# Interleaving of the two norms, edge scores and weight splits across the ScalarE, TensorE and VectorE streams, with early activation-table loads

A Trainium2 kernel in raw Bass, reviewed for correctness before it was run.

## The reference

~~~python
import numpy as np
import jax
import jax.numpy as jnp
def _softmax(x, axis=-1):
    return jax.nn.softmax(x, axis=axis)
def _gelu(x):
    return jax.nn.gelu(x, approximate=True)
def _silu(x):
    return jax.nn.silu(x)
def _sigmoid(x):
    return jax.nn.sigmoid(x)
def _layernorm(x, axis=-1, eps=1e-05):
    m = jnp.mean(x, axis=axis, keepdims=True)
    v = jnp.var(x, axis=axis, keepdims=True)
    return (x - m) / jnp.sqrt(v + eps)
def _scatter_add(tgt, idx, src, axis=0):
    return tgt.at[idx].add(src)
def _segment_sum(src, seg, n):
    return jax.ops.segment_sum(src, seg, n)
kernel_name = 'mk_adj_preln_d2_adj_r2_8a39d0'
def setup_inputs(seed: int=0):
    np.random.seed(seed)
    _w = jnp.asarray
    def _rec_inputs():
        import jax
        import jax.numpy as jnp
        _gk = jax.random.key(seed)
        x = -0.0002928 + 1 * jax.random.normal(jax.random.fold_in(_gk, 1), (32, 256, 256), jnp.float32)
        _a = jax.random.bernoulli(jax.random.fold_in(_gk, 2), 0.0625, (32, 256, 256))
        _a = jnp.logical_or(_a, jnp.swapaxes(_a, -1, -2))
        _a = jnp.logical_or(_a, jnp.eye(256, dtype=bool))
        adj = _a.astype(jnp.int32)
        return (x, adj)
    x, adj = _rec_inputs()
    def _L0_gnn_setup():
        import jax, jax.numpy as jnp
        import numpy as np
        L = 3
        D = 256
        B, N = (8, 512)
        EPS = 1e-05
        def layernorm(x, gamma, beta):
            mu = jnp.mean(x, axis=-1, keepdims=True)
            var = jnp.var(x, axis=-1, keepdims=True)
            return (x - mu) * jax.lax.rsqrt(var + EPS) * gamma + beta
        key = jax.random.key(seed)
        ks = jax.random.split(key, 12)
        s = 1.0 / np.sqrt(D)
        node_features = jax.random.normal(ks[0], (B, N, D), dtype=jnp.float32)
        adjacency_matrix = jax.random.randint(ks[1], (B, N, N), 0, 2, dtype=jnp.int32)
        return {'node_features': node_features, 'adjacency_matrix': adjacency_matrix, 'attn_w': jax.random.normal(ks[2], (L, 2 * D), dtype=jnp.float32) * (1.0 / np.sqrt(2 * D)), 'attn_b': jax.random.normal(ks[3], (L,), dtype=jnp.float32) * 0.01, 'W1': jax.random.normal(ks[4], (L, D, 4 * D), dtype=jnp.float32) * s, 'b1': jnp.zeros((L, 4 * D), dtype=jnp.float32), 'W2': jax.random.normal(ks[5], (L, 4 * D, D), dtype=jnp.float32) * (1.0 / np.sqrt(4 * D)), 'b2': jnp.zeros((L, D), dtype=jnp.float32), 'g1': jnp.ones((L, D), dtype=jnp.float32), 'beta1': jnp.zeros((L, D), dtype=jnp.float32), 'g2': jnp.ones((L, D), dtype=jnp.float32), 'beta2': jnp.zeros((L, D), dtype=jnp.float32)}
    _L0_gnn_all = _L0_gnn_setup()
    _L0_gnn_in = {k: v for k, v in _L0_gnn_all.items() if k in ('attn_w', 'attn_b', 'W1', 'b1', 'W2', 'b2', 'g1', 'beta1', 'g2', 'beta2')}
    del _L0_gnn_all
    def _L1_gnn_setup():
        import jax, jax.numpy as jnp
        import numpy as np
        ALPHA = 0.2
        K_NUM = 16
        NEG_INF = -9000000000000000.0
        key = jax.random.key(seed)
        k1, k2, k3, k4 = jax.random.split(key, 4)
        B, N, F_in, F_out = (4, 1024, 256, 256)
        h = jax.random.normal(k1, (B, N, F_in), dtype=jnp.float32)
        adj = jax.random.randint(k2, (B, N, N), 0, 2, dtype=jnp.int32)
        def xavier(k, shape, gain=1.414):
            fan_in, fan_out = (shape[0], shape[1])
            bound = gain * np.sqrt(6.0 / (fan_in + fan_out))
            return jax.random.uniform(k, shape, jnp.float32, -bound, bound)
        W = xavier(k3, (F_in, F_out))
        a = xavier(k4, (2 * F_out, 1))
        return {'h': h, 'adj': adj, 'W': W, 'a': a}
    _L1_gnn_all = _L1_gnn_setup()
    _L1_gnn_in = {k: v for k, v in _L1_gnn_all.items() if k in ('W', 'a')}
    del _L1_gnn_all
    return {'x': x, 'adj': adj, 'L0_gnn_attn_w': _L0_gnn_in['attn_w'], 'L0_gnn_attn_b': _L0_gnn_in['attn_b'], 'L0_gnn_W1': _L0_gnn_in['W1'], 'L0_gnn_b1': _L0_gnn_in['b1'], 'L0_gnn_W2': _L0_gnn_in['W2'], 'L0_gnn_b2': _L0_gnn_in['b2'], 'L0_gnn_g1': _L0_gnn_in['g1'], 'L0_gnn_beta1': _L0_gnn_in['beta1'], 'L0_gnn_g2': _L0_gnn_in['g2'], 'L0_gnn_beta2': _L0_gnn_in['beta2'], 'L1_gnn_W': _L1_gnn_in['W'], 'L1_gnn_a': _L1_gnn_in['a']}
def reference(x, adj, L0_gnn_attn_w, L0_gnn_attn_b, L0_gnn_W1, L0_gnn_b1, L0_gnn_W2, L0_gnn_b2, L0_gnn_g1, L0_gnn_beta1, L0_gnn_g2, L0_gnn_beta2, L1_gnn_W, L1_gnn_a):
    import jax
    import jax.numpy as jnp
    def _L0_gnn_ref(node_features, adjacency_matrix, attn_w, attn_b, W1, b1, W2, b2, g1, beta1, g2, beta2):
        import jax, jax.numpy as jnp
        import numpy as np
        L = 3
        D = 256
        B, N = (8, 512)
        EPS = 1e-05
        def layernorm(x, gamma, beta):
            mu = jnp.mean(x, axis=-1, keepdims=True)
            var = jnp.var(x, axis=-1, keepdims=True)
            return (x - mu) * jax.lax.rsqrt(var + EPS) * gamma + beta
        n = adjacency_matrix.shape[-1]
        mask = adjacency_matrix.astype(jnp.float32) + jnp.eye(n, dtype=jnp.float32) > 0
        x = node_features
        d = x.shape[-1]
        for l in range(attn_w.shape[0]):
            si = x @ attn_w[l, :d]
            sj = x @ attn_w[l, d:]
            scores = si[:, :, None] + sj[:, None, :] + attn_b[l]
            scores = jnp.where(scores >= 0, scores, 0.2 * scores)
            scores = jnp.where(mask, scores, -jnp.inf)
            attn = jax.nn.softmax(scores, axis=-1)
            agg = jnp.einsum('bij,bjd->bid', attn, x)
            h = layernorm(x + agg, g1[l], beta1[l])
            ff = jax.nn.gelu(h @ W1[l] + b1[l], approximate=False) @ W2[l] + b2[l]
            x = layernorm(h + ff, g2[l], beta2[l])
        return x
    def _L1_gnn_ref(h, adj, W, a):
        import jax, jax.numpy as jnp
        import numpy as np
        ALPHA = 0.2
        K_NUM = 16
        NEG_INF = -9000000000000000.0
        F_out = W.shape[1]
        Wh = jnp.einsum('bnf,fo->bno', h, W)
        a1, a2 = (a[:F_out, 0], a[F_out:, 0])
        e_src = Wh @ a1
        e_dst = Wh @ a2
        e = e_src[:, :, None] + e_dst[:, None, :]
        e = jnp.where(e > 0, e, ALPHA * e)
        e = jnp.where(adj > 0, e, NEG_INF)
        attention = jax.nn.softmax(e, axis=2)
        topk_vals = jax.lax.top_k(attention, K_NUM)[0]
        kth = topk_vals[:, :, -1:]
        attention = jnp.where(attention < kth, 0.0, attention)
        h_prime = jnp.einsum('bij,bjo->bio', attention, Wh)
        return jax.nn.elu(h_prime)
    h = jnp.maximum(_layernorm(x, axis=-1), 0.0)
    x = x + _L0_gnn_ref(h, adj, L0_gnn_attn_w, L0_gnn_attn_b, L0_gnn_W1, L0_gnn_b1, L0_gnn_W2, L0_gnn_b2, L0_gnn_g1, L0_gnn_beta1, L0_gnn_g2, L0_gnn_beta2)
    h = jnp.maximum(_layernorm(x, axis=-1), 0.0)
    x = x + _L1_gnn_ref(h, adj, L1_gnn_W, L1_gnn_a)
    return x
_drawn_inputs = setup_inputs
def setup_inputs(seed=0):
    import zlib
    import numpy as np
    out = dict(_drawn_inputs(seed))
    spreads = {'L0_gnn_b1': (0.0, 0.1),
     'L0_gnn_b2': (0.0, 0.1),
     'L0_gnn_g1': (1.0, 0.2),
     'L0_gnn_beta1': (0.0, 0.1),
     'L0_gnn_g2': (1.0, 0.2),
     'L0_gnn_beta2': (0.0, 0.1)}
    factors = {'L0_gnn_attn_b': 180.025}
    for name, (base, spread) in spreads.items():
        noise = np.random.default_rng([zlib.crc32(name.encode()), seed]).standard_normal(out[name].shape)
        drawn = base * np.exp(spread * noise) if base else spread * noise
        out[name] = jnp.asarray(drawn.astype(out[name].dtype))
    for name, factor in factors.items():
        out[name] = (out[name] * factor).astype(out[name].dtype)
    return out
~~~

## The kernel before

This version passed the check below.

Parts that the change does not touch are left out, as marked.

~~~python
import concourse.bass as bass
from concourse import mybir
from contextlib import ExitStack
def gnn_adjacency_kernel(nc, x, adj, vectors, attn_b, w1, b1, w2, w_out, a_out, neg_mask, out):
    F32 = mybir.dt.float32
    F32R = mybir.dt.float32r
    BF16 = mybir.dt.bfloat16
    I32 = mybir.dt.int32
    ALU = mybir.AluOpType
    ACT = mybir.ActivationFunctionType
    AX = mybir.AxisListType
    P = 128
    BATCH, N, D = x.shape
    LAYERS, HIDDEN = w1.shape[0], w1.shape[2]
    GRAPHS = 2
    GROUPS = BATCH // GRAPHS
    NB = N // P
    KB = D // P
    TILES = GRAPHS * NB
    FB = HIDDEN // P
    TOK = TILES * P
    UNITS = LAYERS * GROUPS
    EPS = 1e-5
    SLOPE = 0.2
    TOP = 16
    DMA = 16
    VEC = ("w_src", "w_dst", "gamma1", "beta1", "b2", "gamma2", "beta2")
    NV = len(VEC)
# ... lines 29 to 34 left out
    with ctx:
        def sb(name, shape, dt):
            return ctx.enter_context(nc.sbuf_tensor(name, shape, dt))
        def sem(name):
            return ctx.enter_context(nc.semaphore(name))
        state = sb("state", [P, GROUPS, TILES, D], F32)
        w1_hi = sb("w1_hi", [P, KB, HIDDEN], F32R)
        w1_lo = sb("w1_lo", [P, KB, HIDDEN], F32R)
        w2_hi = sb("w2_hi", [P, FB, D], F32R)
        w2_lo = sb("w2_lo", [P, FB, D], F32R)
        w_raw = sb("w_raw", [P, 2, 1024], F32)
        vec = sb("vec", [P, LAYERS, NV, D], F32)
        mask = sb("mask", [P, 2, TILES, N], BF16)
        prob = sb("prob", [P, TILES, N], F32)
# ... lines 49 to 56 left out
        g_raw = sb("g_raw", [P, 2, TOK], F32)
        gt_hi = sb("gt_hi", [P, FB, TOK], F32R)
        gt_lo = sb("gt_lo", [P, FB, TOK], F32R)
        ident = sb("ident", [P, P], F32)
        ident_r = sb("ident_r", [P, P], F32R)
        neg_diag = sb("neg_diag", [P, P], BF16)
        b1_col = sb("b1_col", [P, LAYERS * FB], F32)
        ab_col = sb("ab_col", [P, LAYERS], F32)
        src_dst = sb("src_dst", [P, 2, TILES], F32)
        src_b = sb("src_b", [P, TILES], F32)
        dst_hi = sb("dst_hi", [P, TILES], F32R)
        dst_lo = sb("dst_lo", [P, TILES], F32R)
        neg_max = sb("neg_max", [P, TILES], F32)
        row_sum = sb("row_sum", [P, TILES], F32)
        row_inv = sb("row_inv", [P, TILES], F32)
        neg_inv = sb("neg_inv", [P, TILES], F32)
        stats = sb("stats", [P, TILES, 6], F32)
        mean_var = sb("mean_var", [P, TILES, 2], F32)
        var_eps = sb("var_eps", [P, TILES], F32)
        rstd = sb("rstd", [P, TILES], F32)
        minus_half = sb("minus_half", [P, TILES], F32)
        top8 = sb("top8", [P, TILES, 8], F32)
        next8 = sb("next8", [P, TILES, 8], F32)
        mask_dram = nc.dram_tensor("mask_store", [GROUPS, P, TILES * N], BF16, kind="Internal").ap()
        z_ps = ctx.enter_context(nc.psum_tensor("z_ps", [P, 2, TOK], F32))
        y_ps = ctx.enter_context(nc.psum_tensor("y_ps", [P, TILES, D], F32))
        s_ps = ctx.enter_context(nc.psum_tensor("s_ps", [P, TILES, D], F32))
        t_ps = ctx.enter_context(nc.psum_tensor("t_ps", [P, 2, TOK], F32))
        wh_hi = [gt_hi[:, 2 * i:2 * i + 2, :].rearrange("p f (c d) -> p (f c) d", d=D)
                 for i in range(2)]
        wh_lo = [gt_lo[:, 2 * i:2 * i + 2, :].rearrange("p f (c d) -> p (f c) d", d=D)
                 for i in range(2)]
        elu = [vec[:, 1 + i, 0:TILES, :] for i in range(2)]
        wh_unused = vec[:, 0, 2:2 + TILES, :].bitcast(BF16).rearrange("p c (s n) -> p c s n", s=2)
        agg_ps = z_ps[:, :, :].rearrange("p b (c d) -> p (b c) d", d=D)
        wo_hi, wo_lo = w1_hi[:, 0, :], w1_lo[:, 0, :]
        const_loaded = sem("const_loaded")
        const_set = sem("const_set")
        ident_set = sem("ident_set")
        x_loaded = [sem(f"x_loaded{i}") for i in range(2)]
        adj_loaded = [sem(f"adj_loaded{i}") for i in range(2)]
        adj_eye = sem("adj_eye")
        mask_made = sem("mask_made")
        mask_stored = sem("mask_stored")
        in_normed = sem("in_normed")
        x_ready = sem("x_ready")
        w_loaded = [sem(f"w_loaded{i}") for i in range(2)]
        w_hi_done = sem("w_hi_done")
        w_split = sem("w_split")
        mask_loaded = sem("mask_loaded")
        node_scores = sem("node_scores")
# ... lines 108 to 138 left out
        g_split = sem("g_split")
        y_done = sem("y_done")
        res2_done = sem("res2_done")
        norm2_done = sem("norm2_done")
# ... lines 143 to 153 left out
        top8_done = sem("top8_done")
        replaced = sem("replaced")
        next8_done = sem("next8_done")
        kept_done = sem("kept_done")
        neg_part = sem("neg_part")
        pos_part = sem("pos_part")
        elu_exp = sem("elu_exp")
        elu_done = sem("elu_done")
        out_ready = sem("out_ready")
        out_stored = [sem(f"out_stored{i}") for i in range(2)]
        block = ctx.enter_context(nc.Block())
        def final_steps(eng, step):
            step(0, 0)
            with eng.Fori(0, GROUPS // 2 - 1) as i:
                step(2 * i + 1, 1)
                step(2 * i + 2, 0)
            step(GROUPS - 1, 1)
        def wait_alone(eng, semaphore, count):
            eng.wait_ge(semaphore, count)
            eng.nop(nofuse=True)
        CHUNKS = 4
        NORMS_IN = GROUPS
        def norm1_index(u):
            return NORMS_IN + (0 if isinstance(u, int) and u == 0 else 2 * u - 1)
        def norm2_index(t):
            last = isinstance(t, int) and t == UNITS - 1
            return NORMS_IN + 2 * t + (1 if last else 2)
        def norm3_index(d):
            return NORMS_IN + 2 * UNITS + d
        def weight_chunk(hi, k):
            w1_part, w2_part = (w1_hi, w2_hi) if hi else (w1_lo, w2_lo)
            if k < 2:
                return w1_part[:, k, :]
            return w2_part[:, (k - 2) * 4:(k - 1) * 4, :].rearrange("p f d -> p (f d)")
        @block.sync
        def _(sp):
            sp.dma_start(ident[:, :], neg_mask[:, 0:P]).then_inc(const_loaded, DMA)
            sp.dma_start(g_raw[:, 0, 0:P], neg_mask[:, P:2 * P]).then_inc(const_loaded, DMA)
            sp.dma_start(b1_col[:, :], b1).then_inc(const_loaded, DMA)
            sp.dma_start(ab_col[:, :], attn_b.partition_broadcast(P)).then_inc(const_loaded, DMA)
            sp.dma_start(vec[:, :, :, :].rearrange("p l v d -> p (l v d)"),
                         vectors.partition_broadcast(P)).then_inc(const_loaded, DMA)
            def load_group(g, slot):
# ... lines 197 to 207 left out
            load_group(1, 1)
            with sp.Fori(0, GROUPS // 2 - 1) as i:
                for slot in range(2):
                    g = 2 * i + slot
# ... lines 212 to 215 left out
            def load_mask(u):
                slot = u % 2
                g = u % GROUPS
                if not (isinstance(u, int) and u == 0):
                    wait_alone(sp, mask_loaded, DMA * u)
                if not (isinstance(u, int) and u < 2):
                    wait_alone(sp, scores_done, u - 1)
                sp.dma_start(mask[:, bass.ds(slot, 1), :, :].rearrange("p s c n -> p (s c n)"),
                             mask_dram[bass.ds(g, 1), :, :].rearrange("g p n -> (g p) n")
                             ).then_inc(mask_loaded, DMA)
            def load_weights(l, k):
                if k < 2:
                    src = w1[bass.ds(l, 1), k * P:(k + 1) * P, :].rearrange("l p n -> (l p) n")
                    dst = w_raw[:, k % 2, :]
                else:
                    f0 = (k - 2) * 4
                    src = w2[bass.ds(l, 1), f0 * P:(f0 + 4) * P, :].rearrange(
                        "l (f p) d -> p (l f) d", p=P)
                    dst = w_raw[:, k % 2, :].rearrange("p (f d) -> p f d", f=4)
                if not (isinstance(l, int) and l == 0 and k < 2):
                    wait_alone(sp, w_split, CHUNKS * l + k - 1)
                sp.dma_start(dst, src).then_inc(w_loaded[k % 2], DMA)
            def layer_loads(l, units):
                load_weights(l, 2)
                load_weights(l, 3)
                with sp.Fori(0, units) as g:
                    load_mask(l * GROUPS + g + 3)
            load_mask(0)
# ... lines 244 to 246 left out
            load_mask(2)
            with sp.Fori(0, LAYERS - 1) as l:
                layer_loads(l, GROUPS)
                load_weights(l + 1, 0)
                load_weights(l + 1, 1)
            layer_loads(LAYERS - 1, GROUPS - 3)
            wait_alone(sp, g_split, FB * UNITS)
            sp.dma_start(g_raw[:, 0, :].rearrange("p (k d) -> p k d", k=KB),
                         w_out.rearrange("(k p) d -> p k d", p=P)).then_inc(wo_loaded, DMA)
# ... lines 256 to 258 left out
            def load_again(d, slot):
                if isinstance(d, int) and d < 2:
                    wait_alone(sp, w_split, CHUNKS * LAYERS)
                    wait_alone(sp, res2_done, 2 * UNITS)
                else:
# ... lines 264 to 288 left out
        def _(pool):
# ... lines 290 to 320 left out
            def feed_scale(l, t):
# ... lines 322 to 326 left out
                nc.gpsimd.tensor_tensor(unit_state(t), unit_state(t), row(l, "beta2"), ALU.add
                                        ).then_inc(x_ready, 1)
            def step(l, t, l_next=None, l_after=None):
                if l_next is not None:
                    gather_scale(l_next, t + 1)
# ... lines 332 to 365 left out
            def final_step(k, p):
                last = isinstance(k, int) and k == GROUPS - 1
                if not last:
                    root(norm3_index(k + 1))
                    final_mask(k + 1, 1 - p, (k + 1) // 2)
                if not (isinstance(k, int) and k == 0):
                    add_result(k - 1, 1 - p)
                if not (isinstance(k, int) and k + 2 >= GROUPS):
                    add_input(k + 2, p, (k + 2) // 2)
            add_input(0, 0, 0)
# ... lines 376 to 378 left out
            final_step(0, 0)
            with pool.Fori(0, GROUPS // 2 - 2) as i:
                final_step(2 * i + 1, 1)
                final_step(2 * i + 2, 0)
# ... lines 383 to 387 left out
        def _(act):
            def unit_state(u):
                return state[:, bass.ds(u % GROUPS, 1), :, :].rearrange("p g c d -> p (g c d)")
            with act.Fori(0, GROUPS) as g:
                act.wait_ge(in_normed, g + 1)
                nc.scalar.activation(unit_state(g), unit_state(g), ACT.Relu).then_inc(x_ready, 1)
            def edge_scores(u):
                act.wait_ge(scores_done, u + 1)
                act.wait_ge(src_done, u + 1)
                if not (isinstance(u, int) and u == 0):
                    act.wait_ge(pt_done, u)
                for c in range(TILES):
                    ins = nc.scalar.activation(prob[:, c, :], s_ps[:, c, :], ACT.Identity,
                                               bias=src_b[:, c:c + 1])
                ins.then_inc(edges_done, 1)
            def exps(u):
                act.wait_ge(max_done, u + 1)
                for c in range(TILES):
                    ins = nc.scalar.activation(prob[:, c, :], prob[:, c, :], ACT.Exp,
                                               bias=neg_max[:, c:c + 1],
                                               accum_out=row_sum[:, c:c + 1])
                ins.then_inc(exp_done, 1)
            def transposed_hi(u):
                if not (isinstance(u, int) and u == 0):
                    act.wait_ge(agg_done, u)
                act.wait_ge(pt_done, u + 1)
                for b in range(GRAPHS):
                    nc.scalar.activation(pt_hi[:, b, :, :].rearrange("p j i -> p (j i)"),
                                         t_ps[:, b, :], ACT.Copy).then_inc(pt_hi_done, 1)
            def h_hi(v, func=ACT.Copy, base=0):
                if not base:
                    if not (isinstance(v, int) and v == 0):
                        act.wait_ge(z_done, FB * v)
                act.wait_ge(ht_done, v + base + 1)
                for k in range(KB):
                    nc.scalar.activation(ht_hi[:, k, :], t_ps[:, k, :], func).then_inc(ht_hi_done, 1)
            def gelu(l, t, f):
                act.wait_ge(z_done, FB * t + f + 1)
                if f >= 2:
                    act.wait_ge(g_split, FB * t + f - 1)
                nc.scalar.activation(g_raw[:, f % 2, :], z_ps[:, f % 2, :], ACT.Gelu,
                                     bias=b1_col[:, bass.ds(l * FB + f, 1)]).then_inc(g_done, 1)
                act.wait_ge(g_done, FB * t + f + 1)
                nc.scalar.activation(gt_hi[:, f, :], g_raw[:, f % 2, :], ACT.Copy
                                     ).then_inc(g_hi_done, 1)
            def split_weights(l):
                for k in range(CHUNKS):
                    act.wait_ge(w_loaded[k % 2], DMA * (2 * l + k // 2 + 1))
                    nc.scalar.activation(weight_chunk(True, k), w_raw[:, k % 2, :], ACT.Copy
                                         ).then_inc(w_hi_done, 1)
            def step(l, t, gathers=True, attends=True):
                for f in range(FB):
                    if f == 2 and gathers:
                        transposed_hi(t + 1)
                    gelu(l, t, f)
                if attends:
                    edge_scores(t + 2)
                    exps(t + 2)
                if gathers:
                    h_hi(t + 1)
            edge_scores(0)
            exps(0)
            transposed_hi(0)
            h_hi(0)
            edge_scores(1)
            exps(1)
            with act.Fori(0, LAYERS - 1) as l:
                split_weights(l)
                with act.Fori(0, GROUPS) as g:
                    step(l, l * GROUPS + g)
            last, t0 = LAYERS - 1, (LAYERS - 1) * GROUPS
            split_weights(last)
            with act.Fori(0, GROUPS - 2) as g:
                step(last, t0 + g)
            step(last, UNITS - 2, attends=False)
            step(last, UNITS - 1, gathers=False, attends=False)
            act.wait_ge(wo_loaded, 2 * DMA)
            nc.scalar.activation(wo_hi[:, 0:KB * D], g_raw[:, 0, :], ACT.Copy
                                 ).then_inc(wo_hi_done, 1)
            def project_hi(d, p):
                for b in range(2):
                    act.wait_ge(wh_done, 2 * d + b + 1)
                    nc.scalar.activation(wh_hi[p][:, 2 * b:2 * b + 2, :],
                                         y_ps[:, 2 * b:2 * b + 2, :], ACT.Copy
                                         ).then_inc(wh_hi_done, 1)
            def elu_parts(d, p):
                act.wait_ge(agg_done, UNITS + d + 1)
                act.wait_ge(neg_inv_done, d + 1)
                for c in range(TILES):
                    nc.scalar.activation(elu[p][:, c, :], agg_ps[:, c, :], ACT.Relu,
                                         scale=neg_inv[:, c:c + 1]).then_inc(neg_part, 1)
                for c in range(TILES):
                    ins = nc.scalar.activation(agg_ps[:, c, :], agg_ps[:, c, :], ACT.Relu,
                                               scale=row_inv[:, c:c + 1])
                ins.then_inc(pos_part, 1)
                act.wait_ge(neg_part, TILES * (d + 1))
                nc.scalar.activation(elu[p], elu[p], ACT.Exp, scale=-1.0).then_inc(elu_exp, 1)
            def final_step(k, p):
                more = not (isinstance(k, int) and k == GROUPS - 1)
                exps(UNITS + k)
                if more:
                    h_hi(k + 1, ACT.Relu, UNITS)
                if not (isinstance(k, int) and k == 0):
                    elu_parts(k - 1, 1 - p)
                if more:
# ... lines 493 to 498 left out
            edge_scores(UNITS)
            final_steps(act, final_step)
            act.wait_ge(out_ready, GROUPS - 2)
            elu_parts(GROUPS - 1, 1)
        @block.tensor
        def _(pe):
            def split_product(out_ap, pairs, first=True, last=True):
                for n, (l_hi, l_lo, r_hi, r_lo) in enumerate(pairs):
                    nc.tensor.matmul(out_ap, l_hi, r_hi, start=(first and n == 0), stop=False)
                    nc.tensor.matmul(out_ap, l_hi, r_lo, start=False, stop=False)
                    ins = nc.tensor.matmul(out_ap, l_lo, r_hi, start=False,
                                           stop=(last and n == len(pairs) - 1))
                return ins
            def scores(u, slot=None):
                if slot is None:
                    pe.wait_ge(mask_loaded, DMA * (u + 1))
                    slot = u % 2
                pe.wait_ge(dst_done, u + 1)
                for c in range(TILES):
                    first = c // NB * NB
                    nc.tensor.matmul(s_ps[:, c, :], neg_diag[:, :],
                                     mask[:, bass.ds(slot, 1), c, :].rearrange("p s n -> p (s n)"),
                                     start=True, stop=False)
                    for j in range(NB):
                        cols = s_ps[:, c, j * P:(j + 1) * P]
                        for part in (dst_hi, dst_lo):
                            ins = nc.tensor.matmul(
                                cols, part[:, first + j:first + j + 1].to_broadcast([P, P]),
                                ident_r[:, :], start=False,
                                stop=(part is dst_lo and j == NB - 1))
                ins.then_inc(scores_done, 1)
            def transpose_prob(u, ready):
                pe.wait_ge(ready[0], ready[1])
                for b in range(GRAPHS):
                    for j in range(NB):
                        for i in range(NB):
                            at = j * N + i * P
                            ins = nc.tensor.transpose(t_ps[:, b, at:at + P],
                                                      prob[:, b * NB + i, j * P:(j + 1) * P],
                                                      ident[:, :])
                ins.then_inc(pt_done, 1)
            def aggregate(u, to=s_ps, feat_hi=x_hi, feat_lo=x_lo):
                pe.wait_ge(pt_split, GRAPHS * (u + 1))
                pe.wait_ge(x_split, u + 1)
                for b in range(GRAPHS):
                    for i in range(NB):
# ... lines 545 to 550 left out
            def transpose_h(ready):
                pe.wait_ge(ready[0], ready[1])
                for k in range(KB):
                    for c in range(TILES):
                        ins = nc.tensor.transpose(t_ps[:, k, c * P:(c + 1) * P],
                                                  h[:, c, k * P:(k + 1) * P], ident[:, :])
                ins.then_inc(ht_done, 1)
            def expand(t, f):
                if f == 0:
                    pe.wait_ge(ht_split, KB * (t + 1))
                if f >= 2:
                    pe.wait_ge(g_done, FB * t + f - 1)
                at = slice(f * P, (f + 1) * P)
                split_product(z_ps[:, f % 2, :],
                              [(w1_hi[:, k, at], w1_lo[:, k, at], ht_hi[:, k, :], ht_lo[:, k, :])
                               for k in range(KB)]).then_inc(z_done, 1)
            def contract(t, c):
                at = slice(c * P, (c + 1) * P)
                for f in range(FB):
                    if c == 0:
                        pe.wait_ge(g_split, FB * t + f + 1)
                    pairs = [(gt_hi[:, f, at], gt_lo[:, f, at], w2_hi[:, f, :], w2_lo[:, f, :])]
                    ins = split_product(y_ps[:, c, :], pairs, f == 0, f == FB - 1)
                if c % 2:
                    ins.then_inc(y_done, 1)
            def step(t, gathers=True, attends=True):
                for f in range(FB):
                    if f == 2 and gathers:
                        transpose_prob(t + 1, (exp_done, t + 2))
                    if f == 4 and gathers:
                        aggregate(t + 1)
                    expand(t, f)
                if attends:
                    pe.wait_ge(res1_done, t + 2)
                    scores(t + 2)
                contract(t, 0)
                contract(t, 1)
                contract(t, 2)
                if gathers:
                    transpose_h((h_done, t + 2))
                contract(t, 3)
            pe.wait_ge(ident_set, 3)
            scores(0)
            transpose_prob(0, (exp_done, 1))
            aggregate(0)
            pe.wait_ge(pt_split, GRAPHS)
            transpose_h((h_done, 1))
            pe.wait_ge(res1_done, 1)
            scores(1)
            with pe.Fori(0, LAYERS - 1) as l:
                wait_alone(pe, w_split, CHUNKS * (l + 1))
                with pe.Fori(0, GROUPS) as g:
                    step(l * GROUPS + g)
            t0 = (LAYERS - 1) * GROUPS
            pe.wait_ge(w_split, CHUNKS * LAYERS)
            with pe.Fori(0, GROUPS - 2) as g:
                step(t0 + g)
            step(UNITS - 2, attends=False)
            step(UNITS - 1, gathers=False, attends=False)
            def project(d):
                pe.wait_ge(ht_split, KB * (UNITS + d + 1))
                if not (isinstance(d, int) and d == 0):
                    pe.wait_ge(dst_done, UNITS + d)
                    pe.wait_ge(x_split, UNITS + d)
                for c in range(TILES):
                    at = slice(c * P, (c + 1) * P)
                    ins = split_product(y_ps[:, c, :],
                                        [(ht_hi[:, k, at], ht_lo[:, k, at],
                                          wo_hi[:, k * D:(k + 1) * D],
                                          wo_lo[:, k * D:(k + 1) * D]) for k in range(KB)])
                    if c % 2:
                        ins.then_inc(wh_done, 1)
            def final_scores(d, p):
                pe.wait_ge(mask3_done, d + 1)
                scores(UNITS + d, p)
            def final_step(k, p):
                more = not (isinstance(k, int) and k == GROUPS - 1)
                if more:
                    pe.wait_ge(pt_split, GRAPHS * (UNITS + k))
                    transpose_h((norm3_done, k + 2))
                    project(k + 1)
                    pe.wait_ge(ht_split, KB * (UNITS + k + 2))
                transpose_prob(UNITS + k, (kept_done, k + 1))
                if more:
                    final_scores(k + 1, 1 - p)
                aggregate(UNITS + k, agg_ps, wh_hi[p], wh_lo[p])
            pe.wait_ge(wo_split, 1)
            transpose_h((norm3_done, 1))
            project(0)
            final_scores(0, 0)
            final_steps(pe, final_step)
        @block.vector
        def _(dve):
# ... lines 644 to 661 left out
            dve.wait_ge(const_loaded, 5 * DMA)
            nc.vector.tensor_copy(ident_r[:, :], ident[:, :]).then_inc(ident_set, 1)
            nc.vector.tensor_copy(neg_diag[:, :], g_raw[:, 0, 0:P]).then_inc(ident_set, 2)
            def enter(g, slot, k):
                dve.wait_ge(adj_loaded[slot], DMA * (k + 1))
                edges = h_bias[:, slot, :, :].bitcast(I32)
                for i in range(NB):
                    own = edges[:, i:TILES:NB, i * P:(i + 1) * P]
                    ins = nc.vector.tensor_tensor(own, own, ident[:, :].unsqueeze(1).to_broadcast(
                        [P, GRAPHS, P]), ALU.add)
                ins.then_inc(adj_eye, 1)
# ... lines 673 to 694 left out
            def node_scores_end(u, ins, bias):
# ... lines 696 to 698 left out
                if bias is None:
                    nc.vector.tensor_copy(src_b[:, :], src_dst[:, 0, :]).then_inc(src_done, 1)
                else:
                    nc.vector.tensor_scalar(src_b[:, :], src_dst[:, 0, :], bias, None, ALU.add
                                            ).then_inc(src_done, 1)
                dve.wait_ge(dst_hi_done, u + 1)
                nc.vector.tensor_tensor(dst_lo[:, :], src_dst[:, 1, :], dst_hi[:, :].bitcast(F32),
                                        ALU.subtract).then_inc(dst_done, 1)
            def layer_row(l, name):
                return vec[:, bass.ds(l, 1), VEC.index(name), :].rearrange("p l d -> p (l d)")
            def source_scores(l, u):
                dve.wait_ge(x_ready, u + 1)
                if not (isinstance(u, int) and u == 0):
                    dve.wait_ge(pt_done, u)
                node_products(lambda c: tile_state(u, c), 0, layer_row(l, "w_src"))
            def target_scores(l, u):
                ins = node_products(lambda c: tile_state(u, c), 1, layer_row(l, "w_dst"))
                node_scores_end(u, ins, ab_col[:, bass.ds(l, 1)])
# ... lines 717 to 720 left out
            def row_max(u):
# ... lines 722 to 724 left out
                dve.wait_ge(leaky_done, u + 1)
                nc.vector.tensor_reduce(neg_max[:, :], prob[:, :, :], AX.X, ALU.max, negate=True
                                        ).then_inc(max_done, 1)
            def transposed_low(u):
                for b in range(GRAPHS):
                    dve.wait_ge(pt_hi_done, GRAPHS * u + b + 1)
                    nc.vector.tensor_tensor(
                        pt_lo[:, b, :, :].rearrange("p j i -> p (j i)"), t_ps[:, b, :],
                        pt_hi[:, b, :, :].rearrange("p j i -> p (j i)").bitcast(F32),
                        ALU.subtract).then_inc(pt_split, 1)
            def invert(u):
                dve.wait_ge(exp_done, u + 1)
                nc.vector.reciprocal(row_inv[:, :], row_sum[:, :]).then_inc(inv_done, 1)
            def residual1(u):
                dve.wait_ge(agg_done, u + 1)
                dve.wait_ge(inv_done, u + 1)
                if not (isinstance(u, int) and u == 0):
                    dve.wait_ge(h_bias_done, u)
                    dve.wait_ge(ht_done, u)
# ... lines 744 to 747 left out
                ins.then_inc(res1_done, 1)
            def norm1_moments(u):
                wait_alone(dve, res1_done, u + 1)
                moments(norm1_index(u), lambda c: h[:, c, :])
            def norm1(u):
                normalise(norm1_index(u), lambda c: h[:, c, :], lambda c: h[:, c, :], norm1_done)
            def h_low(v):
                for k in range(KB):
                    dve.wait_ge(ht_hi_done, KB * v + k + 1)
                    nc.vector.tensor_tensor(ht_lo[:, k, :], t_ps[:, k, :],
                                            ht_hi[:, k, :].bitcast(F32), ALU.subtract
                                            ).then_inc(ht_split, 1)
            def feed_low(t, f):
                dve.wait_ge(g_hi_done, FB * t + f + 1)
                nc.vector.tensor_tensor(gt_lo[:, f, :], g_raw[:, f % 2, :],
                                        gt_hi[:, f, :].bitcast(F32), ALU.subtract
                                        ).then_inc(g_split, 1)
            def residual2(t, b):
                dve.wait_ge(y_done, 2 * t + b + 1)
                dve.wait_ge(h_bias_done, t + 1)
                rows = state[:, bass.ds(t % GROUPS, 1), 2 * b:2 * b + 2, :].rearrange(
                    "p g c d -> p (g c) d")
                hb = h_bias[:, bass.ds(t % 2, 1), 2 * b:2 * b + 2, :].rearrange(
                    "p s c d -> p (s c) d")
                nc.vector.tensor_tensor(rows, y_ps[:, 2 * b:2 * b + 2, :], hb, ALU.add
                                        ).then_inc(res2_done, 1)
            def norm2_moments(t):
                wait_alone(dve, res2_done, 2 * (t + 1))
                moments(norm2_index(t), lambda c: tile_state(t, c))
            def norm2(t):
                normalise(norm2_index(t), lambda c: tile_state(t, c), lambda c: tile_state(t, c),
                          norm2_done)
            def split_weights(l):
                for k in range(CHUNKS):
                    dve.wait_ge(w_hi_done, CHUNKS * l + k + 1)
                    nc.vector.tensor_tensor(weight_chunk(False, k), w_raw[:, k % 2, :],
                                            weight_chunk(True, k).bitcast(F32), ALU.subtract
                                            ).then_inc(w_split, 1)
            def step(t, gathers=True, l_after=None):
                for f in range(FB):
                    if gathers:
                        if f == 2:
                            transposed_low(t + 1)
                            invert(t + 1)
                        if f == 5:
                            residual1(t + 1)
                        if f == 6:
                            norm1_moments(t + 1)
                    if l_after is not None:
                        if f == 3:
                            source_scores(l_after, t + 2)
                        if f == 4:
                            target_scores(l_after, t + 2)
                    feed_low(t, f)
                if gathers:
                    norm1(t + 1)
                if l_after is not None:
                    row_max(t + 2)
                residual2(t, 0)
                if gathers:
                    h_low(t + 1)
                residual2(t, 1)
                norm2_moments(t)
                if l_after is not None:
                    x_low(t + 2)
                norm2(t)
            def attend(u):
                source_scores(0, u)
                target_scores(0, u)
                row_max(u)
                x_low(u)
            attend(0)
            transposed_low(0)
            invert(0)
            residual1(0)
            norm1_moments(0)
            norm1(0)
            h_low(0)
            attend(1)
            with dve.Fori(0, LAYERS - 1) as l:
                split_weights(l)
                with dve.Fori(0, GROUPS) as g:
                    t = l * GROUPS + g
                    step(t, l_after=(t + 2) // GROUPS)
            last, t0 = LAYERS - 1, (LAYERS - 1) * GROUPS
            split_weights(last)
            with dve.Fori(0, GROUPS - 2) as g:
                step(t0 + g, l_after=last)
            step(UNITS - 2)
            step(UNITS - 1, gathers=False)
            dve.wait_ge(wo_hi_done, 1)
            nc.vector.tensor_tensor(wo_lo[:, 0:KB * D], g_raw[:, 0, :],
                                    wo_hi[:, 0:KB * D].bitcast(F32), ALU.subtract
                                    ).then_inc(wo_split, 1)
            def norm3_moments(d):
                wait_alone(dve, x1_done, d + 1)
                moments(norm3_index(d), lambda c: tile_state(d, c))
            def norm3(d):
                dve.wait_ge(ht_done, UNITS + d)
                normalise(norm3_index(d), lambda c: tile_state(d, c), lambda c: h[:, c, :],
                          norm3_done)
            def relu_low(d):
                for k in range(KB):
                    dve.wait_ge(ht_hi_done, KB * (UNITS + d) + k + 1)
                    nc.vector.scalar_tensor_tensor(ht_lo[:, k, :], t_ps[:, k, :], 0.0,
                                                   ht_hi[:, k, :].bitcast(F32), ALU.max,
                                                   ALU.subtract).then_inc(ht_split, 1)
            def project_low(d, p):
                for b in range(2):
                    dve.wait_ge(wh_hi_done, 2 * d + b + 1)
                    ins = nc.vector.tensor_tensor(
# ... lines 859 to 890 left out
            def project_scores(d):
                dve.wait_ge(wh_done, 2 * d + 2)
                node_products(lambda c: y_ps[:, c, :], 0, vec[:, 0, 0, :], wh_unused)
                ins = node_products(lambda c: y_ps[:, c, :], 1, vec[:, 0, 1, :], wh_unused)
                node_scores_end(UNITS + d, ins, None)
            rest = g_raw[:, :, :].rearrange("p s (c n) -> p (s c) n", n=N)
            dve.wait_ge(wo_loaded, 2 * DMA)
# ... lines 898 to 902 left out
            def final_step(k, p):
                u = UNITS + k
                more = not (isinstance(k, int) and k == GROUPS - 1)
                if more:
                    norm3_moments(k + 1)
# ... lines 908 to 911 left out
                if more:
                    relu_low(k + 1)
                if not (isinstance(k, int) and k == 0):
                    join_parts(k - 1, 1 - p)
                invert(u)
# ... lines 917 to 926 left out
def kernel(**inputs):
# ... lines 928 to 948 left out
    args = [nc.dram_tensor(k, a.shape, mb.dt.from_np(a.dtype), kind="ExternalInput").ap()
            for k, a in arrays.items()]
    out = nc.dram_tensor("out_x", get["x"].shape, mb.dt.float32, kind="ExternalOutput").ap()
# ... lines 952 to 955 left out
~~~

## The change

The change shortens the stalls between feed-forward units. VectorE's step is cut into `begin` and `complete`, so the next unit's first feed-forward work runs while GpSimd computes the root for `norm2`. The hi/lo weight split moves from a full stop at each layer boundary into the last step of the layer, W1 after the last expansion and W2 after the last contraction. TensorE runs two contractions before the scores of unit t+2. ScalarE issues one-column `Exp` and `Gelu` activations early, so that the table switch falls in idle time.

~~~diff
--- before.py
+++ after.py
@@ -76,8 +76,9 @@
         rstd = sb("rstd", [P, TILES], F32)
         minus_half = sb("minus_half", [P, TILES], F32)
         top8 = sb("top8", [P, TILES, 8], F32)
         next8 = sb("next8", [P, TILES, 8], F32)
+        table_out = sb("table_out", [P, 2], F32)
         mask_dram = nc.dram_tensor("mask_store", [GROUPS, P, TILES * N], BF16, kind="Internal").ap()
         z_ps = ctx.enter_context(nc.psum_tensor("z_ps", [P, 2, TOK], F32))
         y_ps = ctx.enter_context(nc.psum_tensor("y_ps", [P, TILES, D], F32))
         s_ps = ctx.enter_context(nc.psum_tensor("s_ps", [P, TILES, D], F32))
@@ -171,8 +172,9 @@
         def wait_alone(eng, semaphore, count):
             eng.wait_ge(semaphore, count)
             eng.nop(nofuse=True)
         CHUNKS = 4
+        W1_CHUNKS, W2_CHUNKS = (0, 1), (2, 3)
         NORMS_IN = GROUPS
         def norm1_index(u):
             return NORMS_IN + (0 if isinstance(u, int) and u == 0 else 2 * u - 1)
         def norm2_index(t):
@@ -429,35 +431,46 @@
                                      bias=b1_col[:, bass.ds(l * FB + f, 1)]).then_inc(g_done, 1)
                 act.wait_ge(g_done, FB * t + f + 1)
                 nc.scalar.activation(gt_hi[:, f, :], g_raw[:, f % 2, :], ACT.Copy
                                      ).then_inc(g_hi_done, 1)
-            def split_weights(l):
-                for k in range(CHUNKS):
+            def split_weights(l, chunks):
+                for k in chunks:
                     act.wait_ge(w_loaded[k % 2], DMA * (2 * l + k // 2 + 1))
                     nc.scalar.activation(weight_chunk(True, k), w_raw[:, k % 2, :], ACT.Copy
                                          ).then_inc(w_hi_done, 1)
-            def step(l, t, gathers=True, attends=True):
+            def fetch_table(func):
+                column = 0 if func is ACT.Exp else 1
+                nc.scalar.activation(table_out[:, column:column + 1], ident[:, 0:1], func)
+            def step(l, t, gathers=True, attends=True, w1_next=False):
                 for f in range(FB):
                     if f == 2 and gathers:
                         transposed_hi(t + 1)
                     gelu(l, t, f)
+                if w1_next:
+                    split_weights(l + 1, W1_CHUNKS)
                 if attends:
                     edge_scores(t + 2)
-                    exps(t + 2)
+                    fetch_table(ACT.Exp)
                 if gathers:
                     h_hi(t + 1)
+                if attends:
+                    exps(t + 2)
+                    fetch_table(ACT.Gelu)
             edge_scores(0)
             exps(0)
             transposed_hi(0)
+            split_weights(0, W1_CHUNKS)
             h_hi(0)
+            split_weights(0, W2_CHUNKS)
             edge_scores(1)
             exps(1)
             with act.Fori(0, LAYERS - 1) as l:
-                split_weights(l)
-                with act.Fori(0, GROUPS) as g:
+                with act.Fori(0, GROUPS - 1) as g:
                     step(l, l * GROUPS + g)
+                step(l, l * GROUPS + GROUPS - 1, w1_next=True)
+                act.wait_ge(y_done, 2 * GROUPS * (l + 1))
+                split_weights(l + 1, W2_CHUNKS)
             last, t0 = LAYERS - 1, (LAYERS - 1) * GROUPS
-            split_weights(last)
             with act.Fori(0, GROUPS - 2) as g:
                 step(last, t0 + g)
             step(last, UNITS - 2, attends=False)
             step(last, UNITS - 1, gathers=False, attends=False)
@@ -579,13 +592,13 @@
                         transpose_prob(t + 1, (exp_done, t + 2))
                     if f == 4 and gathers:
                         aggregate(t + 1)
                     expand(t, f)
+                contract(t, 0)
+                contract(t, 1)
                 if attends:
                     pe.wait_ge(res1_done, t + 2)
                     scores(t + 2)
-                contract(t, 0)
-                contract(t, 1)
                 contract(t, 2)
                 if gathers:
                     transpose_h((h_done, t + 2))
                 contract(t, 3)
@@ -596,14 +609,13 @@
             pe.wait_ge(pt_split, GRAPHS)
             transpose_h((h_done, 1))
             pe.wait_ge(res1_done, 1)
             scores(1)
+            pe.wait_ge(w_split, CHUNKS)
             with pe.Fori(0, LAYERS - 1) as l:
-                wait_alone(pe, w_split, CHUNKS * (l + 1))
                 with pe.Fori(0, GROUPS) as g:
                     step(l * GROUPS + g)
             t0 = (LAYERS - 1) * GROUPS
-            pe.wait_ge(w_split, CHUNKS * LAYERS)
             with pe.Fori(0, GROUPS - 2) as g:
                 step(t0 + g)
             step(UNITS - 2, attends=False)
             step(UNITS - 1, gathers=False, attends=False)
@@ -776,42 +788,46 @@
                 moments(norm2_index(t), lambda c: tile_state(t, c))
             def norm2(t):
                 normalise(norm2_index(t), lambda c: tile_state(t, c), lambda c: tile_state(t, c),
                           norm2_done)
-            def split_weights(l):
-                for k in range(CHUNKS):
+            def split_weights(l, chunks):
+                for k in chunks:
                     dve.wait_ge(w_hi_done, CHUNKS * l + k + 1)
                     nc.vector.tensor_tensor(weight_chunk(False, k), w_raw[:, k % 2, :],
                                             weight_chunk(True, k).bitcast(F32), ALU.subtract
                                             ).then_inc(w_split, 1)
-            def step(t, gathers=True, l_after=None):
-                for f in range(FB):
-                    if gathers:
-                        if f == 2:
-                            transposed_low(t + 1)
-                            invert(t + 1)
-                        if f == 5:
-                            residual1(t + 1)
-                        if f == 6:
-                            norm1_moments(t + 1)
-                    if l_after is not None:
-                        if f == 3:
-                            source_scores(l_after, t + 2)
-                        if f == 4:
-                            target_scores(l_after, t + 2)
-                    feed_low(t, f)
+            def begin(t, gathers=True):
+                feed_low(t, 0)
+                feed_low(t, 1)
+                if gathers:
+                    transposed_low(t + 1)
+                    invert(t + 1)
+                feed_low(t, 2)
+            def complete(t, gathers=True, l_after=None, l_weights=None):
+                feed_low(t, 3)
+                if gathers:
+                    residual1(t + 1)
+                    norm1_moments(t + 1)
+                feed_low(t, 4)
+                feed_low(t, 5)
                 if gathers:
                     norm1(t + 1)
+                feed_low(t, 6)
+                feed_low(t, 7)
+                if l_after is not None:
+                    source_scores(l_after, t + 2)
+                    target_scores(l_after, t + 2)
+                if l_weights is not None:
+                    split_weights(l_weights, W1_CHUNKS)
+                residual2(t, 0)
                 if l_after is not None:
                     row_max(t + 2)
-                residual2(t, 0)
                 if gathers:
                     h_low(t + 1)
                 residual2(t, 1)
-                norm2_moments(t)
                 if l_after is not None:
                     x_low(t + 2)
-                norm2(t)
+                norm2_moments(t)
             def attend(u):
                 source_scores(0, u)
                 target_scores(0, u)
                 row_max(u)
@@ -820,22 +836,35 @@
             transposed_low(0)
             invert(0)
             residual1(0)
             norm1_moments(0)
+            split_weights(0, W1_CHUNKS)
             norm1(0)
             h_low(0)
+            split_weights(0, W2_CHUNKS)
             attend(1)
+            begin(0)
             with dve.Fori(0, LAYERS - 1) as l:
-                split_weights(l)
-                with dve.Fori(0, GROUPS) as g:
+                with dve.Fori(0, GROUPS - 1) as g:
                     t = l * GROUPS + g
-                    step(t, l_after=(t + 2) // GROUPS)
+                    complete(t, l_after=(t + 2) // GROUPS)
+                    begin(t + 1)
+                    norm2(t)
+                t = l * GROUPS + GROUPS - 1
+                complete(t, l_after=l + 1, l_weights=l + 1)
+                split_weights(l + 1, W2_CHUNKS)
+                begin(t + 1)
+                norm2(t)
             last, t0 = LAYERS - 1, (LAYERS - 1) * GROUPS
-            split_weights(last)
             with dve.Fori(0, GROUPS - 2) as g:
-                step(t0 + g, l_after=last)
-            step(UNITS - 2)
-            step(UNITS - 1, gathers=False)
+                complete(t0 + g, l_after=last)
+                begin(t0 + g + 1)
+                norm2(t0 + g)
+            complete(UNITS - 2)
+            begin(UNITS - 1, gathers=False)
+            norm2(UNITS - 2)
+            complete(UNITS - 1, gathers=False)
+            norm2(UNITS - 1)
             dve.wait_ge(wo_hi_done, 1)
             nc.vector.tensor_tensor(wo_lo[:, 0:KB * D], g_raw[:, 0, :],
                                     wo_hi[:, 0:KB * D].bitcast(F32), ALU.subtract
                                     ).then_inc(wo_split, 1)
~~~

## The check

The check is the build for the chip, then a run in the instruction-level simulator with its race detector on. The run must end, and the outputs must be finite and agree with the reference within bounds. The ways it can end:

A. it passes
B. a data race: two accesses to the same memory (SBUF, PSUM or DRAM) that nothing orders, a PSUM bank conflict among them
C. a semaphore race: a wait that different increments can meet, or an increment or clear that is not ordered with a wait and can change what the wait sees
D. deadlock or hang: instructions wait on each other for ever, whether the build finds the cycle, the simulator stops, or the run times out
E. NaN or inf turns up in an output or on the way
F. wrong values: finite, but they differ from the reference by more than the check allows
G. a read of memory that was never written or still holds another tile's data, or an access out of bounds
H. the build refuses the kernel: no space, an operand or instruction that the hardware rules do not allow, or a check of the builder such as low-precision accumulation
I. the chip stops the program with an error

## The review, before the run

Sizes: GROUPS 16, UNITS 48, FB 8, KB 2, CHUNKS 4.

**W1 overwrite.** In step t=16l+15, ScalarE writes `w1_hi` after `gelu(l, t, 7)`, which waits `z_done` for 8t+8. Every `expand` of layer l has therefore finished. VectorE writes `w1_lo` after `w_hi_done`. TensorE lost its per-layer `w_split` wait, but `expand(t+1, 0)` waits `ht_split` for KB*(t+2). `h_low(t+1)` follows `split_weights(l_weights, W1_CHUNKS)` in VectorE's order. Relying on a later increment from the same engine already occurs in `enter` and `edge_scores`. Safe.

**W2 overwrite.** `act.wait_ge(y_done, 2 * GROUPS * (l + 1))` equals two increments for each of 16(l+1) units, so `contract(t, 3)` is done. The new W2 is read only after `g_split` reaches 8(t+1)+1. That comes from `begin(t+1)`, issued after the W2 split. Safe.

**Weight loads.** SP issues chunks 0 and 1 of layer l+1 after `load_mask(16l+18)`, which needs `scores_done` 16l+17, produced in step 16l+14. ScalarE needs them one step later. Chunk 2 waits `w_split` 4(l+1)+1, met by the split inside `complete`. In the prologue, the W1 split releases chunks 2 and 3, and `attend(1)` follows the W2 split without a cycle. Successive loads on one `w_loaded` semaphore remain separated by splits.

**PSUM.**
- `y_ps`: `contract(t, 0)` waits `g_split`, which follows both `residual2(t-1, *)`. `residual2(t, 0)` reads the first bank while `contract(t, 2)` writes the second.
- `s_ps`: `scores(t+2)` still waits `res1_done` t+2. `aggregate(t+2)` waits `pt_split`.
- `t_ps`: `transpose_prob` follows the `ht_split` wait, and `transpose_h` follows `pt_split`.
- `z_ps`: the `g_done` waits are unchanged.

**Wait cycles in a step.** VectorE's `residual1(t+1)` after `feed_low(t, 3)` needs `aggregate(t+1)`, which follows `expand(t, 3)`. That expansion needs only earlier gelus. `scores(t+2)` needs `dst_done`, which precedes `residual2(t, 0)`, whose `y_done` comes from `contract(t, 1)`, now ahead of scores. `h_hi(t+1)` before `exps(t+2)` waits for `transpose_h`, which does not need those exps. `begin(t+1)` needs `exp_done` t+3, met by the earlier `row_max(t+2)`. It does not need `norm2(t)`, whose result is used 16 units later.

**Single buffers.** `row_sum` is rewritten after `max_done`, so after `invert(t+1)`. `row_inv` is read by `residual1(t+1)` before `invert(t+2)`. The statistics keep their index order: `norm1(t+1)` at 2t+1, then `norm2(t)` at 2t+2, with only `begin`, and the W2 split at the end of an early layer, between the second's moments and its normalisation. `source_scores` keeps its `pt_done` wait.

**Trip counts.** VectorE runs `begin(0)`, then 15+1 units per early layer, then 14, then 46 and 47. Each unit gets one begin, one complete and one norm2.

**Table fetch.** `ident` is long loaded and never rewritten. `table_out` is never read, and its two columns are rewritten only after cross-engine waits. `Copy` in `h_hi` between the `Exp` fetch and `exps` should not undo the fetch: per the Trainium skill ("ScalarE: Activation LUTs"), copy is filler in every set. Numerics are unchanged.

**Space.** The visible buffers, with 36,864 bytes assumed for the eight left out, come to about 211.9 KB per partition. About 212,992 bytes are usable per the Trainium skill ("SBUF — State Buffer"). Eight more bytes fit, even padded to 64.

**Least trust.** GpSimd's stream is unchanged and mostly left out. `x_low(t+2)` now precedes `norm2_moments(t)`. If GpSimd ran the root for `norm2(t)` before making `x_hi` for t+2, VectorE and GpSimd would block each other at t=0. The five hidden lines of `feed_scale` fit a root followed by the scaling. The old VectorE order put `x_low` before `norm2`, so `x_hi` then had to precede `feed_scale`. On that reading the move is safe.

A 85%, B 3%, C 1%, D 7%, E 0.5%, F 1%, G 0.5%, H 1.5%, I 0.5%.

Forecast: A.

## The result

The version passed the check.

## An earlier try

An earlier version of this change failed with a data race:

~~~text
RaceCondition: Single-core race (core 0)
WRITE(table_out) without proper synchronization with prior op WRITE(table_out) which is Activation instruction #63, but this WRITE is only synchronized with Activation instructions through #62.
Prior Instruction I-1027 : ACT Activation out=[dt.float32@table_out_set:[[1, 128], [1, 1]]] in=[dt.float32@ident_set:[[128, 128], [1, 1]], 0, 1, 0] func=ActivationFunctionType.Exp 
Current Instruction I-1039 : ACT Activation out=[dt.float32@table_out_set:[[1, 128], [1, 1]]] in=[dt.float32@ident_set:[[128, 128], [1, 1]], 0, 1, 0] func=ActivationFunctionType.Gelu 
~~~

From that version to this one:

~~~diff
--- before.py
+++ after.py
@@ -71,19 +71,19 @@
         row_inv = sb("row_inv", [P, TILES], F32)
         neg_inv = sb("neg_inv", [P, TILES], F32)
         stats = sb("stats", [P, TILES, 6], F32)
         mean_var = sb("mean_var", [P, TILES, 2], F32)
         var_eps = sb("var_eps", [P, TILES], F32)
         rstd = sb("rstd", [P, TILES], F32)
         minus_half = sb("minus_half", [P, TILES], F32)
         top8 = sb("top8", [P, TILES, 8], F32)
         next8 = sb("next8", [P, TILES, 8], F32)
-        table_out = sb("table_out", [P, 1], F32)
+        table_out = sb("table_out", [P, 2], F32)
         mask_dram = nc.dram_tensor("mask_store", [GROUPS, P, TILES * N], BF16, kind="Internal").ap()
         z_ps = ctx.enter_context(nc.psum_tensor("z_ps", [P, 2, TOK], F32))
         y_ps = ctx.enter_context(nc.psum_tensor("y_ps", [P, TILES, D], F32))
         s_ps = ctx.enter_context(nc.psum_tensor("s_ps", [P, TILES, D], F32))
         t_ps = ctx.enter_context(nc.psum_tensor("t_ps", [P, 2, TOK], F32))
         wh_hi = [gt_hi[:, 2 * i:2 * i + 2, :].rearrange("p f (c d) -> p (f c) d", d=D)
                  for i in range(2)]
         wh_lo = [gt_lo[:, 2 * i:2 * i + 2, :].rearrange("p f (c d) -> p (f c) d", d=D)
                  for i in range(2)]
@@ -432,19 +432,20 @@
                 act.wait_ge(g_done, FB * t + f + 1)
                 nc.scalar.activation(gt_hi[:, f, :], g_raw[:, f % 2, :], ACT.Copy
                                      ).then_inc(g_hi_done, 1)
             def split_weights(l, chunks):
                 for k in chunks:
                     act.wait_ge(w_loaded[k % 2], DMA * (2 * l + k // 2 + 1))
                     nc.scalar.activation(weight_chunk(True, k), w_raw[:, k % 2, :], ACT.Copy
                                          ).then_inc(w_hi_done, 1)
             def fetch_table(func):
-                nc.scalar.activation(table_out[:, :], ident[:, 0:1], func)
+                column = 0 if func is ACT.Exp else 1
+                nc.scalar.activation(table_out[:, column:column + 1], ident[:, 0:1], func)
             def step(l, t, gathers=True, attends=True, w1_next=False):
                 for f in range(FB):
                     if f == 2 and gathers:
                         transposed_hi(t + 1)
                     gelu(l, t, f)
                 if w1_next:
                     split_weights(l + 1, W1_CHUNKS)
                 if attends:
                     edge_scores(t + 2)
~~~

## Which parts matter

Each of these was run through the same check:

- the change without its part at lines 583 to 601 (from `if attends:`) of the kernel before: passed the check

## Why

**`table_out`, where the earlier try failed.** There, `Exp` and `Gelu` fetches shared one column. The message fits a count along ScalarE's stream:
- 16 `Relu` instructions, then 24 in the prologue, make 40.
- `step(0, 0)` adds 16 for its gelus and 2 for `transposed_hi(1)`, which makes 58.
- `edge_scores(2)` ends at 62, so the `Exp` fetch is #63.
- `h_hi(1)` takes #64 and #65, `exps(2)` takes #66 to #69, and the `Gelu` fetch is #70.

Before #70, ScalarE has waited on `ht_done` and `max_done`. `row_max` waits on `leaky_done`, whose producer is not shown. The latest ScalarE work that the message counts as known is #62, the instruction that carries `ins.then_inc(edges_done, 1)`. The `Exp` fetch is one later and carries no increment, so the second write was unordered.

With `column = 0 if func is ACT.Exp else 1`, the two writes no longer touch the same bytes. Each column is next written one step later. By then the first gelu of that step, #71, has run, together with `act.wait_ge(g_done, FB * t + f + 1)`. That is ScalarE's wait on its own later increment, and it covers both #63 and #70. Between the failing and the passing version only these lines differ, so the split of columns decides.

**W1 without a TensorE wait.** `complete` runs `split_weights(l_weights, W1_CHUNKS)` before `h_low(t + 1)`. `expand(t + 1, 0)` waits on `pe.wait_ge(ht_split, KB * (t + 1))`, taken with the next unit's number, so it sees both W1 halves. With the split after `h_low`, TensorE could read an old `w1_lo` (not run). On the other side, ScalarE splits after `gelu(l, t, 7)`, whose `z_done` wait shows that every `expand` of the layer has ended.

**W2.** `act.wait_ge(y_done, 2 * GROUPS * (l + 1))` is 32 at the first boundary and 64 at the second, at two increments per unit. It is needed: `h_hi(t + 1)` only shows that `contract(t, 2)` is past, while `contract(t, 3)` still reads W2. Dropping it would leave that overwrite unordered (not run). The new `w2_lo` is written before `begin(t + 1)`, and `contract(t + 1, 0)` waits for the `g_split` that `begin` starts to raise.

**TensorE order.** The run without the part from line 583 to 601 keeps `scores` before the first two contractions and keeps `wait_alone(pe, w_split, CHUNKS * (l + 1))` in the layer loop. It passed. So the new order is not needed for progress: `dst_done` for t+2 comes from `target_scores`, ahead of `residual2(t, 0)` in VectorE's code. The later wait `pe.wait_ge(w_split, CHUNKS * LAYERS)` lies outside that part, so the last layer leans on `ht_split` in both runs.

**Norms.** Between `norm2_moments(t)` and `norm2(t)` stand at most `begin(t + 1)` and, at the end of an early layer, `split_weights(l + 1, W2_CHUNKS)`. Neither calls `moments`, and the next `norm1_moments` comes after `norm2(t)`. So the single statistics buffers keep the order 2t+1, 2t+2. With `begin` moved one unit ahead, the loops hold 46 of each call; `begin(0)` and the written-out tail make up 48 of each.

**Not settled.** GpSimd's lines are mostly left out, so why `x_low(t + 2)` may precede `norm2_moments(t)` rests on the pass. Whether the change saves time is not shown.

## On a chip

The pass says nothing about whether a fetch really moves the table load into idle time. The Trainium skill ("ScalarE activation tables: per-element evaluation and per-set limits") says that the compiler back end places the loads, per block and by longest run, so a profile on a chip would have to show it. By the code no result depends on it, since nothing reads `table_out`.

## The review in hindsight

The forecast of A was right, and the steps that carried it hold: W1 through `ht_split`, W2 through the `y_done` count of 2 per unit, and one `begin`, `complete` and `norm2` for each unit.

One step was too thin. The review closed `table_out` with "its two columns are rewritten only after cross-engine waits". It named no wait and did not ask why there are two columns. Between the `Exp` and the `Gelu` fetch of one step there are cross-engine waits too, on `ht_done` and `max_done`, so the same sentence would have cleared the one-column version that failed. A wait that closes it is the one on `g_done` in the next step's first gelu, after both fetches.

The phrase "now ahead of scores" is true of the code, but progress does not hang on that order; the run with the old TensorE part passed.

## What to carry to other kernels

When an instruction is added only for a side effect, its output is still a write that must be ordered, even on one engine such as ScalarE and even if nothing reads it. Do not ask whether some wait lies between two writes; ask which instruction of the writing engine that wait proves finished, and whether it is at or past the first write. When a wait is removed because a later increment stands in for it, check that the increment is on a compute instruction or a drain that follows the protected write in its engine's code, or that it follows a wait for that write, as when another engine writes. This does not carry over to DMA writes in general: a later DMA's increment need not show that an earlier DMA has landed, for example when the later one runs on fewer SDMA engines.
